# A change to a kernel

A Trainium2 kernel in Tile for eight cores. Each change is traced through the code before it is run; then its result is given, and at the end why.

## The inputs

From the reference program:

~~~python
kernel_name = 'mk_conv_preact_d2_conv_nhwc768_c8d5a5'
~~~

The reference program's inputs, by name, type and shape, before any split over the cores:

~~~text
x: bfloat16 [4, 32, 32, 768]
L0_conv_Wq: bfloat16 [768, 768]
L0_conv_bq: bfloat16 [768]
L0_conv_Wk: bfloat16 [768, 768]
L0_conv_bk: bfloat16 [768]
L0_conv_Wv: bfloat16 [768, 768]
L0_conv_bv: bfloat16 [768]
L0_conv_Wp: bfloat16 [768, 768]
L0_conv_bp: bfloat16 [768]
L0_conv_rel_h: bfloat16 [63, 64]
L0_conv_rel_w: bfloat16 [63, 64]
L1_conv_qkv_w: bfloat16 [2304, 768]
L1_conv_out_w: bfloat16 [768, 768]
~~~

## The kernel

This version passes the check below.

~~~python
from contextlib import ExitStack
import numpy as np
import ml_dtypes
import concourse.tile as tile
from concourse import bass, mybir
from concourse.libnrt import PhysicalAddress, get_dma_mask_from_physical, logical_to_physical_core_id
BF = mybir.dt.bfloat16
F32 = mybir.dt.float32
ALU = mybir.AluOpType
ACTF = mybir.ActivationFunctionType
ENG = mybir.EngineType
C = 768
NC = 6
HD = 64
OWN, HALO = 512, 96
MY = OWN + HALO
T = 1024
BIG = -30000.0
BIGD = 2.0 ** 60
def input_shard_spec():
    return {}
def _slot_rows(h):
    if h == 0:
        return list(range(32))
    return list(range(16, 32)) + [13, 14, 15] + list(range(0, 13))
def _tables():
    sel_h = np.zeros((2, 63, 1024), np.float32)
    for h in range(2):
        rho = _slot_rows(h)
        for s in range(32):
            for j in range(32):
                sel_h[h, rho[s] - rho[j] + 31, s * 32 + j] = 1
    sel_w = np.zeros((63, 1024), np.float32)
    for s in range(32):
        for j in range(32):
            sel_w[s - j + 31, s * 32 + j] = 1
    onehot = np.zeros((64, 1024), np.float32)
    for s in range(32):
        for w in range(32):
            onehot[s, s * 32 + w] = 1
            onehot[32 + w, s * 32 + w] = 1
    mask = np.zeros((2, 64, 512), np.float32)
    for h in range(2):
        rho = _slot_rows(h)
        for s in range(16):
            ci = min(max(rho[s], 3), 28)
            for w in range(32):
                cj = min(max(w, 3), 28)
                for j in range(32):
                    if abs(rho[j] - ci) > 3:
                        mask[h, j, s * 32 + w] = BIG
                    if abs(j - cj) > 3:
                        mask[h, 32 + j, s * 32 + w] = BIG
    ind = np.zeros((768, 32), np.float32)
    ind[np.arange(768), np.arange(768) // 24] = 1
    return sel_h, sel_w, onehot, mask, ind
def kernel(tc, ins, outs):
    nc = tc.nc
    out = outs[0].rearrange("b h w c -> (b h w) c")
    xf = ins["x"].rearrange("b h w c -> (b h w) c")
    bf = lambda a: np.ascontiguousarray(a).astype(ml_dtypes.bfloat16)
    sel_h, sel_w, onehot, mask, ind = _tables()
    selh_d = nc.inline_tensor(bf(sel_h), "c_selh")
    selw_d = nc.inline_tensor(bf(sel_w), "c_selw")
    oh_d = nc.inline_tensor(bf(onehot), "c_oh")
    mask_d = nc.inline_tensor(bf(mask), "c_mask")
    ident_d = nc.inline_tensor(bf(np.eye(128)), "c_ident")
    half = ind[0:384, 0:16]
    avg_d = nc.inline_tensor(bf((half @ half.T).reshape(3, 128, 384).transpose(1, 0, 2)), "c_avg")
    ones_np = np.ones((128, 2, 64), np.float32)
    ones_np[96:, 1] = 0
    ones_d = nc.inline_tensor(bf(ones_np), "c_ones")
    gather = [nc.dram_tensor(f"gather_buf{i}", [8, n, C], BF) for i, n in enumerate((128, 128, 128, 64, 64))]
    pid = nc.partition_id(engines=[ENG.SP, ENG.Activation])
    h = pid % 2
    G = [list(range(8))]
    with ExitStack() as es:
        con = es.enter_context(tc.sbuf_pool(name="con", bufs=1))
        ident = con.tile([128, 128], BF, name="ident")
        ones = con.tile([128, 2, 64], BF, name="ones")
        avg = con.tile([128, 3, 384], BF, name="avg")
        bq_b = con.tile([128, 3], BF, name="bq_b")
        bk_b = con.tile([128, 3], BF, name="bk_b")
        bp_b = con.tile([128, 6], BF, name="bp_b")
        bvl = con.tile([128, 6], BF, name="bvl")
        bias_f = con.tile([128, 12], F32, name="bias_f")
        eps = con.tile([128, 1], F32, name="eps")
        flg = con.tile([128, 36], F32, name="flg")
        tiny = con.tile([128, 1], F32, name="tiny")
        zt = con.tile([128, 288], BF, name="zt")
        xT = con.tile([128, NC, T], BF, name="xT")
        wp = con.tile([128, NC, C], BF, name="wp")
        OT = con.tile([128, 3, T], BF, name="OT")
        OTr = [con.tile([128, OWN], BF, name=f"OTr{p}") for p in range(3)]
        OTh = [con.tile([128, HALO], BF, name=f"OTh{p}") for p in range(3)]
        wtall = con.tile([128, 8, 6, 384], BF, name="wtall")
        st_mine = [con.tile([128, 3, 2], F32, name=f"st_mine{i}") for i in range(2)]
        st_peer = [con.tile([128, 3, 2], F32, name=f"st_peer{i}") for i in range(2)]
        cc = es.enter_context(tc.collective(
            replica_groups=G, sems=15,
            shared_outs=[t[:] for t in OTr + OTh] + [wtall[:], st_peer[0][:], st_peer[1][:]] + [g[:, :, :] for g in gather]))
        S_W, S_O, S_ST, S_G, S_H = 0, 1, 4, 6, 11
        def arm_info(arm, to):
            r = arm.logical % 8
            tp = logical_to_physical_core_id(arm.logical - r + to, arm.node_id_4)
            pa = PhysicalAddress.from_phys(tp)
            mask_ = get_dma_mask_from_physical(int(arm) % 128, tp)
            return dict(pid=pa.pnc, routing_id=pa.rid, dma_engine_mask=mask_), bin(mask_).count("1")
        ei = 0
        def evac(out_, in_, bias=None, scale=None, eng=None):
            nonlocal ei
            if eng is None:
                eng = "va"[ei % 2] if not (bias is not None and scale is not None) else "v"
                ei += 1
            if eng == "v":
                if bias is None and scale is None:
                    nc.vector.tensor_copy(out_, in_)
                elif scale is None:
                    nc.vector.tensor_scalar(out_, in_, bias, None, ALU.add)
                elif bias is None:
                    nc.vector.tensor_scalar(out_, in_, scale, None, ALU.mult)
                else:
                    nc.vector.tensor_scalar(out_, in_, bias, scale, ALU.add, ALU.mult)
            else:
                if bias is None:
                    if scale is None:
                        nc.scalar.copy(out_, in_)
                    else:
                        nc.scalar.mul(out_, in_, scale)
                else:
                    nc.scalar.activation(out_, in_, ACTF.Identity, bias=bias)
        def mm64(o, lhsT, rhs, start, stop, **kw):
            m = o.shape[0]
            for a in range(0, m, 64):
                b = min(a + 64, m)
                nc.tensor.matmul(o[a:b], lhsT=lhsT[:, a:b], rhs=rhs, start=start, stop=stop, **kw)
        def bank():
            return psm.tile([128, 512], F32, name="pa", tag="a")
        def bank2():
            return psm.tile([128, 2, 512], F32, name="pss", tag="s")
        def bank_o():
            return psm.tile([128, 512], F32, name="po", tag="o")
        keep = es.enter_context(ExitStack())
        sb0 = keep.enter_context(tc.sbuf_pool(name="sb0", bufs=1))
        QA = sb0.tile([128, 6, T], BF, name="QA")
        KA = sb0.tile([128, 6, T], BF, name="KA")
        VA = sb0.tile([128, 8, 384], BF, name="VA")
        sbp = keep.enter_context(tc.sbuf_pool(name="sbp", bufs=4))
        tr = keep.enter_context(ExitStack())
        sbx = tr.enter_context(tc.sbuf_pool(name="sbx", bufs=1))
        xn = sbx.tile([128, NC, T], BF, name="xn")
        wq = sbx.tile([128, NC, 384], BF, name="wq")
        wk = sbx.tile([128, NC, 384], BF, name="wk")
        wv = sbx.tile([128, NC, 384], BF, name="wv")
        wnat = sbx.tile([128, 3, C], BF, name="wnat")
        wts = sbx.tile([128, 6, 384], BF, name="wts")
        Rh = sbx.tile([128, 32, 32], BF, name="Rh")
        Rw = sbx.tile([128, 32, 32], BF, name="Rw")
        selh = sbx.tile([63, 1024], BF, name="selh")
        selw = sbx.tile([63, 1024], BF, name="selw")
        relh = sbx.tile([63, 2, 64], BF, name="relh")
        relw = sbx.tile([63, 2, 64], BF, name="relw")
        xnat = [sbx.tile([128, C], BF, name=f"xnat{t}") for t in range(8)]
        nc.gpsimd.memset(zt[:], 0.0)
        with tc.manual_schedule(engines={ENG.SP, ENG.Activation, ENG.Pool}):
            nc.scalar.dma_start(out=ident[:], in_=ident_d[:, :])
            nc.gpsimd.dma_start(out=ones[:], in_=ones_d[:, :, :])
            for arm in tc.SwitchCoreId([ENG.SP, ENG.Activation], n=128):
                r = arm.logical % 8
                rows = [r // 2 * 32 + q for q in _slot_rows(r % 2)]
                for t in range(8):
                    eng = nc.sync if t % 2 else nc.scalar
                    rt = rows[4 * t:4 * t + 4]
                    k0 = 0
                    while k0 < 4:
                        k1 = k0 + 1
                        while k1 < 4 and rt[k1] == rt[k1 - 1] + 1:
                            k1 += 1
                        eng.dma_start(out=xnat[t][32 * k0:32 * k1, :], in_=xf[32 * rt[k0]:32 * (rt[k0] + k1 - k0), :])
                        k0 = k1
            nc.scalar.preload_act_table_set("natural_log_exp_and_others")
            for i in range(2):
                nc.gpsimd.dma_start(out=relw[:, i, :], in_=ins["L0_conv_rel_w"][:, :])
                nc.gpsimd.dma_start(out=relh[:, i, :], in_=ins["L0_conv_rel_h"][:, :])
            nc.gpsimd.dma_start(out=selw[:], in_=selw_d[:, :])
            nc.gpsimd.dma_start(out=avg[:], in_=avg_d[:, :, :])
            nc.sync.dma_start(out=selh[:], in_=selh_d[bass.ds(h, 1), :, :].rearrange("o p f -> (o p) f"))
            wsl = lambda n: ins[n][:, bass.ds(h * 384, 384)].rearrange("(c p) f -> p c f", p=128)
            nc.sync.dma_start(out=wq[:], in_=wsl("L0_conv_Wq"))
            for arm in tc.SwitchCoreId([ENG.SP], n=128):
                r = arm.logical % 8
                if r < 6:
                    srcw = ins["L1_conv_qkv_w"][r * 384:(r + 1) * 384, :]
                else:
                    srcw = ins["L1_conv_out_w"][(r - 6) * 384:(r - 5) * 384, :]
                nc.sync.dma_start(out=wnat[:], in_=srcw.rearrange("(b p) d -> p b d", p=128))
            nc.sync.dma_start(out=wk[:], in_=wsl("L0_conv_Wk"))
            nc.sync.dma_start(out=wv[:], in_=wsl("L0_conv_Wv"))
            for par in range(2):
                o = KA[:].rearrange("p (a b) t -> p a b t", b=2)[64 * (1 - par):64 * (1 - par) + 64, :, par, :]
                for a in range(3):
                    nc.sync.dma_start(out=o[:, a, :], in_=oh_d[:, :])
            wpr = ins["L0_conv_Wp"]
            nc.sync.dma_start(out=wp[:, 0:3, :], in_=wpr[bass.ds(h * 384, 384), :].rearrange("(c p) f -> p c f", p=128))
            nc.sync.dma_start(out=wp[:, 3:6, :], in_=wpr[bass.ds(384 - h * 384, 384), :].rearrange("(c p) f -> p c f", p=128))
            with nc.allow_non_contiguous_dma("small bias loads"):
                vec = lambda n, o, l: ins[n][bass.ds(o, l)].rearrange("(c p) -> p c", p=128)
                nc.scalar.dma_start(out=bq_b[:], in_=vec("L0_conv_bq", h * 384, 384))
                nc.scalar.dma_start(out=bk_b[:], in_=vec("L0_conv_bk", h * 384, 384))
                nc.sync.dma_start(out=bvl[:, 0:3], in_=vec("L0_conv_bv", h * 384, 384))
                nc.sync.dma_start(out=bvl[:, 3:6], in_=vec("L0_conv_bv", 384 - h * 384, 384))
                nc.gpsimd.dma_start(out=bp_b[:], in_=ins["L0_conv_bp"].rearrange("(c p) -> p c", p=128))
        nc.gpsimd.memset(eps[:], 1e-5)
        nc.gpsimd.memset(flg[:], 0.0)
        nc.gpsimd.memset(tiny[:], 1.0 / BIGD)
        class Norm:
            def __init__(self, name, n, c0):
                self.n, self.c0 = n, c0
                self.hl = con.tile([128, 2, n, 2], BF, name=f"hl{name}")
                self.g = con.tile([128, n, 2], F32, name=f"g{name}")
                self.t = con.tile([128, n], F32, name=f"t{name}")
                self.r = con.tile([128, n], F32, name=f"r{name}")
                self.nb = con.tile([128, n], F32, name=f"nb{name}")
            def sums(self, ps, src):
                hl = self.hl
                nc.vector.tensor_copy(hl[:, 0], src)
                nc.vector.tensor_sub(hl[:, 1], src, hl[:, 0])
                for co in range(self.n):
                    near = [(k, ci) for k in range(2) for ci in range(self.n) if ci // 3 == co // 3 and abs(ci - co) < 2]
                    for k, ci in near:
                        mm64(ps[:, co, :], avg[:, ci % 3, co % 3 * 128:(co % 3 + 1) * 128], hl[:, k, ci, :], (k, ci) == near[0], (k, ci) == near[-1], skip_group_check=True)
            def rstd(self):
                g, t, r = self.g, self.t, self.r
                nc.vector.tensor_mul(t[:], g[:, :, 0], g[:, :, 0])
                nc.vector.tensor_sub(t[:], g[:, :, 1], t[:])
                nc.scalar.activation(t[:], t[:], ACTF.Ln, bias=eps[:])
                nc.scalar.activation(r[:], t[:], ACTF.Exp, scale=-0.5)
                nc.vector.scalar_tensor_tensor(self.nb[:], g[:, :, 0], -1.0, r[:], ALU.mult, ALU.mult)
            def scale(self, c):
                k = c - self.c0
                return self.r[:, k:k + 1], self.nb[:, k:k + 1]
        n0 = Norm("n0", 6, 0)
        ms = es.enter_context(ExitStack())
        ps0 = ms.enter_context(tc.psum_pool(name="ps0", bufs=1))
        sb_sq = ms.enter_context(tc.sbuf_pool(name="sbsq", bufs=8))
        ms.enter_context(tc.manual_schedule(engines={ENG.PE, ENG.DVE, ENG.Activation}))
        xps = [[ps0.tile([128, 2, 512], BF, name=f"xps{hf}{j}") for j in range(3)] for hf in range(2)]
        csum = ps0.tile([128, 6, 2], F32, name="csum")
        nc.tensor.matmul(csum[:].rearrange("p c k -> p (c k)"), lhsT=zt[:, 0:128], rhs=zt[:, 0:12], start=True, stop=False, skip_group_check=True)
        xsq = [sb_sq.tile([128, C], BF, name="xsq") for _ in range(8)]
        def x_sums(t):
            for c in range(NC):
                cs = slice(c * 128, c * 128 + 128)
                nc.tensor.matmul(csum[:, c, 0:1], lhsT=xnat[t][:, cs], rhs=ones[:, 0, 0:1], start=False, stop=t == 7, skip_group_check=True)
                nc.tensor.matmul(csum[:, c, 1:2], lhsT=xsq[t][:, cs], rhs=ones[:, 0, 0:1], start=False, stop=t == 7, skip_group_check=True)
        for t in range(8):
            nc.vector.tensor_mul(xsq[t][:], xnat[t][:], xnat[t][:])
        for hf in range(2):
            for t in range(4 * hf, 4 * hf + 4):
                for c in range(NC):
                    nc.tensor.transpose(xps[hf][c // 2][:, c % 2, (t % 4) * 128:(t % 4 + 1) * 128], xnat[t][:, c * 128:(c + 1) * 128], ident[:])
                if t:
                    x_sums(t - 1)
            for j in range(3):
                nc.scalar.copy(xT[:, 2 * j:2 * j + 2, hf * 512:hf * 512 + 512], xps[hf][j][:])
        x_sums(7)
        gps = ps0.tile([128, 6, 2], F32, name="gps")
        n0.sums(gps, csum[:])
        nc.vector.tensor_scalar(n0.g[:], gps[:], 1.0 / (24 * T), None, ALU.mult)
        n0.rstd()
        for c in range(NC):
            sc, sh = n0.scale(c)
            if c in (1, 4):
                nc.scalar.activation(xn[:, c, :], xT[:, c, :], ACTF.Identity, bias=sh, scale=sc)
            else:
                nc.vector.tensor_scalar(xn[:, c, :], xT[:, c, :], sc, sh, ALU.mult, ALU.add)
        nc.vector.tensor_copy(bias_f[:, 0:3], bq_b[:])
        nc.vector.tensor_copy(bias_f[:, 3:6], bk_b[:])
        ms.close()
        psx = es.enter_context(ExitStack())
        psm = psx.enter_context(tc.psum_pool(name="psm", bufs=2, reuse_waits="tile"))
        def gather_weights():
            for c in range(NC):
                ps = psm.tile([128, 384], BF, name="pswt", tag="o")
                for b in range(3):
                    nc.tensor.transpose(ps[:, b * 128:(b + 1) * 128], wnat[:, b, c * 128:(c + 1) * 128], ident[:])
                evac(wts[:, c, :], ps[:])
            return cc.remote_dma_broadcast_einops(
                wtall[:].rearrange("p r c f -> p r (c f)"), wts[:].rearrange("p c f -> p (c f)"),
                remote_sem=cc.sems[S_W], repeat="R p f -> S p R f")
        late = [None]
        def qk_half(w, p, i, dst, bias0, scale, ps=None):
            if ps is None:
                ps = bank()[:]
            for c in range(NC):
                mm64(ps, w[:, c, p * 128:(p + 1) * 128], xn[:, c, i * 512:(i + 1) * 512], c == 0, c == NC - 1)
            for par in range(2):
                pr = slice(64 * par, 64 * par + 64)
                evac(dst[pr, 2 * p + par, i * 512:(i + 1) * 512], ps[pr, :], bias_f[pr, bias0 + p:bias0 + p + 1], scale, late[0])
        def v_tile(t):
            ps = bank()
            for c in range(NC):
                mm64(ps[:, 0:384], xn[:, c, t * 128:(t + 1) * 128], wv[:, c, :], c == 0, c == NC - 1)
            evac(VA[:, t, :], ps[:, 0:384])
        def rel_bias(p, i, ps=None):
            if ps is None:
                ps = bank()[:]
            pq = ps.rearrange("p (s w) -> p s w", w=32)
            for k in range(32):
                for par in range(2):
                    src = slice(64 * par, 64 * par + 64)
                    d0 = 64 * (1 - par)
                    q = QA[:, 2 * p + par, i * 512:(i + 1) * 512].rearrange("p (s w) -> p s w", w=32)
                    nc.tensor.matmul(pq[d0 + 32:d0 + 64, :, k], lhsT=Rw[src, k, :], rhs=q[src, :, k], start=True, stop=True, skip_group_check=True)
                    if k % 2 == 0:
                        s = k // 2
                        nc.tensor.matmul(pq[d0:d0 + 32, s, :], lhsT=Rh[src, 16 * i + s, :], rhs=q[src, s, :], start=True, stop=True, skip_group_check=True)
            for par in range(2):
                d = slice(64 * (1 - par), 64 * (1 - par) + 64)
                evac(QA[d, 2 * p + par, i * 512:(i + 1) * 512], ps[d, :], eng=late[0])
        t2 = bank2()
        qk_half(wq, 0, 1, QA, 0, None, t2[:, 0, :])
        qk_half(wk, 0, 0, KA, 3, 0.125)
        for sel, rel, R in ((selw, relw, Rw), (selh, relh, Rh)):
            for i in range(2):
                ps = bank_o()
                mm64(ps[:], rel[:].rearrange("t i c -> t (i c)"), sel[:, i * 512:(i + 1) * 512], True, True)
                evac(R[:].rearrange("p s j -> p (s j)")[:, i * 512:(i + 1) * 512], ps[:])
        rel_bias(0, 1, bank_o()[:])
        qk_half(wk, 0, 1, KA, 3, 0.125)
        inc_w = gather_weights()
        def inverse(pd, dst, fcol):
            nc.vector.tensor_scalar(dst, pd, BIGD, None, ALU.min, ALU.max, accum_out=flg[:, 2 * fcol:2 * fcol + 1])
            nc.scalar.activation(dst, dst, ACTF.Ln, bias=tiny[:])
            nc.scalar.activation(dst, dst, ACTF.Exp, scale=-1.0, accum_out=flg[:, 2 * fcol + 1:2 * fcol + 2])
        def bias_p():
            bps = psm.tile([128, 6], F32, name="psbp", tag="a")
            for m in range(NC):
                for c in range(NC):
                    nc.tensor.matmul(bps[:, m:m + 1], lhsT=wp[:, c, m * 128:(m + 1) * 128], rhs=bvl[:, c:c + 1], start=c == 0, stop=c == NC - 1)
            nc.vector.tensor_add(bias_f[:, 6:12], bps[:], bp_b[:])
        L1 = {}
        def open_l1():
            tr.close()
            sb1 = keep.enter_context(tc.sbuf_pool(name="sb1", bufs=1, reuse_waits="tile"))
            QA1 = L1["QA1"] = sb1.tile([128, 12, OWN], BF, name="QA1")
            KA1 = L1["KA1"] = sb1.tile([128, 12, 640], BF, name="KA1")
            VA1 = L1["VA1"] = sb1.tile([128, 5, 768], BF, name="VA1")
            L1["x1"] = sb1.tile([128, NC, MY], BF, name="x1")
            L1["x1n"] = sb1.tile([128, NC, 640], BF, name="x1n")
            nc.gpsimd.memset(L1["x1n"][:, :, MY:640], 0.0)
            nc.gpsimd.memset(KA1[:, :, MY:640], 0.0)
            for par in range(2):
                pr = slice(64 * (1 - par), 64 * (1 - par) + 64)
                for a in range(6):
                    nc.sync.dma_start(out=QA1[pr, 2 * a + par, :], in_=mask_d[bass.ds(h, 1), :, :].rearrange("o p f -> (o p) f"))
                    nc.sync.dma_start(out=KA1[pr, 2 * a + par, 0:MY], in_=oh_d[:, 0:MY])
        q_, k_, b_ = lambda p, i: qk_half(wq, p, i, QA, 0, None), lambda p, i: qk_half(wk, p, i, KA, 3, 0.125), rel_bias
        fill = {0: lambda: (v_tile(0), v_tile(1)), 1: lambda: v_tile(2), 2: lambda: (q_(0, 0), v_tile(3)), 3: lambda: v_tile(4),
                4: lambda: (b_(0, 0), v_tile(5)), 5: lambda: v_tile(6), 6: lambda: v_tile(7),
                8: lambda: q_(1, 1), 10: lambda: k_(1, 0), 12: lambda: b_(1, 1), 13: lambda: k_(1, 1), 18: lambda: q_(1, 0), 20: lambda: b_(1, 0),
                22: lambda: q_(2, 1), 24: lambda: k_(2, 0), 27: lambda: k_(2, 1), 29: lambda: b_(2, 1), 33: lambda: q_(2, 0), 36: lambda: b_(2, 0),
                38: open_l1, 39: bias_p}
        units = [(p, i, kt) for p in range(3) for i in (1, 0) for kt in range(8)]
        state = {}
        def l0_scores(u):
            p, i, kt = units[u]
            ps = bank2()
            for par in range(2):
                hd = 2 * p + par
                mm64(ps[:, par, :], KA[:, hd, kt * 128:(kt + 1) * 128], QA[:, hd, i * 512:(i + 1) * 512], True, True)
            pt = sbp.tile([128, 2, 512], BF, name="pt")
            nc.scalar.activation(pt[:], ps[:], ACTF.Exp)
            state[u] = pt
        def l0_av(u):
            p, i, kt = units[u]
            pt = state.pop(u)
            if kt == 0:
                state["po"] = bank_o()
                state["acc"] = sbp.tile([128, 2, 512], BF, name="acc", bufs=2)
                state["p0"] = pt
            po, acc = state["po"], state["acc"]
            for par in range(2):
                hd = 2 * p + par
                nc.tensor.matmul(po[64 * par:64 * par + 64, :], lhsT=VA[:, kt, hd * 64:hd * 64 + 64], rhs=pt[:, par, :], start=kt == 0, stop=kt == 7, skip_group_check=True)
            if kt == 1:
                nc.vector.tensor_add(acc[:], state["p0"][:], pt[:])
            elif kt > 1:
                nc.vector.tensor_add(acc[:], acc[:], pt[:])
            if kt == 7:
                return lambda: l0_norm(p, i, po, acc)
        def l0_norm(p, i, po, acc):
            pd = bank()
            for par in range(2):
                nc.tensor.matmul(pd[64 * par:64 * par + 64, :], lhsT=ones[:, 0, :], rhs=acc[:, par, :], start=True, stop=True)
            rec = sbp.tile([128, 512], F32, name="rec", bufs=2)
            inverse(pd[:], rec[:], 2 * p + i)
            nc.vector.tensor_mul(OT[:, p, i * 512:(i + 1) * 512], po[:], rec[:])
            for arm in tc.SwitchCoreId([ENG.Pool], n=128):
                r = arm.logical % 8
                to, n = arm_info(arm, r ^ 1)
                if i:
                    sends = [(512, 512, 0)] if r % 2 == 0 else [(608, 416, 0), (512, 96, 416)]
                else:
                    sends = [(416, 96, 0)] if r % 2 == 0 else [(0, 96, 0)]
                dst, sem = (OTr[p], cc.sems[S_O + p]) if i else (OTh[p], cc.sems[S_H + p])
                for a, ln, d in sends:
                    cc.remote_dma(dst[:, d:d + ln], OT[:, p, a:a + ln], remote_sem=sem, **to)
                cc.wait_inc(sem, n * (2 if i and r % 2 == 0 else 1), acquire=[dst[:]])
        pend = {}
        nu = len(units)
        for u in range(nu):
            l0_scores(u)
            if u >= 2:
                nx = l0_av(u - 2)
                if nx:
                    pend[u + 1] = nx
            if u in pend:
                pend.pop(u)()
            late[0] = "v" if u >= 16 else None
            if u in fill:
                fill[u]()
        x1, x1n, QA1, KA1, VA1 = (L1[k] for k in ("x1", "x1n", "QA1", "KA1", "VA1"))
        cc.wait_inc(cc.sems[S_W], inc_w, acquire=[wtall[:]])
        pa, ph = [None] * 6, [None] * 6
        early = (0, 3, 1, 4, 5)
        def main_only(ms):
            for m in ms:
                mm64(pa[m], ident[:], xT[:, m, 0:OWN], True, False, skip_group_check=True)
                for c in early:
                    src = OT[:, c, 0:OWN] if c < 3 else OTr[c - 3][:, 0:OWN]
                    mm64(pa[m], wp[:, c, m * 128:(m + 1) * 128], src, False, False, skip_group_check=True)
        def halo_only(ms, bank_):
            mm64(bank_, zt[:, 0:128], zt[:], True, False, skip_group_check=True)
            for m in ms:
                mm64(ph[m], ident[:], xT[:, m, OWN:MY], False, False, skip_group_check=True)
                for c in (0, 3, 1, 4):
                    src = OT[:, c, OWN:MY] if c < 3 else OTh[c - 3][:]
                    mm64(ph[m], wp[:, c, m * 128:(m + 1) * 128], src, False, False, skip_group_check=True)
        ms = es.enter_context(ExitStack())
        ms.enter_context(tc.manual_schedule(engines={ENG.PE, ENG.DVE, ENG.Activation}))
        l0_av(nu - 2)
        t2 = bank2()
        pa[0], pa[1] = t2[:, 0, :], t2[:, 1, :]
        main_only([0])
        nx = l0_av(nu - 1)
        main_only([1])
        nx()
        t2 = bank2()
        pa[2], pa[3] = t2[:, 0, :], t2[:, 1, :]
        main_only([2, 3])
        n1 = [Norm(f"n1{hf}", 3, 3 * hf) for hf in range(2)]
        bn1 = con.tile([128, 6, 6], F32, name="bn1")
        mv1 = con.tile([128, 6, 2], F32, name="mv1")
        sq1 = con.tile([128, 6], F32, name="sq1")
        def exchange(hf):
            for arm in tc.SwitchCoreId([ENG.Pool], n=128):
                r = arm.logical % 8
                to, n = arm_info(arm, r ^ 1)
                cc.remote_dma(st_peer[hf][:], st_mine[hf][:], remote_sem=cc.sems[S_ST + hf], **to)
                cc.wait_inc(cc.sems[S_ST + hf], n, acquire=[st_peer[hf][:]])
        def x1_evac(m):
            nc.scalar.activation(x1[:, m, 0:OWN], pa[m], ACTF.Identity, bias=bias_f[:, 6 + m:7 + m])
        def main_last(m):
            mm64(pa[m], wp[:, 2, m * 128:(m + 1) * 128], OT[:, 2, 0:OWN], False, True, skip_group_check=True)
        for m in range(4):
            main_last(m)
        for m in (4, 5):
            pa[m] = bank()[:]
            main_only([m])
            main_last(m)
        def halos():
            for k in range(2):
                t1 = bank_o()[:, 0:3 * HALO].rearrange("p (m t) -> p m t", m=3)
                for m in range(3):
                    ph[3 * k + m] = t1[:, m, :]
                halo_only(range(3 * k, 3 * k + 3), t1.rearrange("p m t -> p (m t)"))
            for m in range(6):
                for c, src in ((2, OT[:, 2, OWN:MY]), (5, OTh[2][:])):
                    mm64(ph[m], wp[:, c, m * 128:(m + 1) * 128], src, False, c == 5, skip_group_check=True)
        for hf in range(2):
            ms_ = range(3 * hf, 3 * hf + 3)
            cs = slice(3 * hf, 3 * hf + 3)
            for m in ms_:
                nc.vector.bn_stats(bn1[:, m, :], pa[m])
            for m in ms_:
                nc.vector.bn_aggr(mv1[:, m, :], bn1[:, m, :])
            nc.vector.tensor_add(mv1[:, cs, 0], mv1[:, cs, 0], bias_f[:, 6 + 3 * hf:9 + 3 * hf])
            nc.vector.tensor_mul(sq1[:, cs], mv1[:, cs, 0], mv1[:, cs, 0])
            nc.vector.tensor_add(mv1[:, cs, 1], mv1[:, cs, 1], sq1[:, cs])
            for m in ((0, 1), (2, 3))[hf]:
                x1_evac(m)
            gps = psm.tile([128, 3, 2], F32, name="gps", tag="s")
            n1[hf].sums(gps, mv1[:, cs, :])
            nc.vector.tensor_scalar(st_mine[hf][:], gps[:], 0.5 / 24, None, ALU.mult)
            exchange(hf)
            if hf == 0:
                halos()
        for m in (4, 5):
            x1_evac(m)
        for m in range(6):
            nc.scalar.activation(x1[:, m, OWN:MY], ph[m], ACTF.Identity, bias=bias_f[:, 6 + m:7 + m])
        def x1_norm(hf):
            nc.vector.tensor_add(n1[hf].g[:], st_mine[hf][:], st_peer[hf][:])
            n1[hf].rstd()
            for c in range(3 * hf, 3 * hf + 3):
                sc, sh = n1[hf].scale(c)
                nc.vector.tensor_scalar(x1n[:, c, 0:MY], x1[:, c, :], sc, sh, ALU.mult, ALU.add)
        x1_norm(0)
        sbq = keep.enter_context(tc.sbuf_pool(name="sbq", bufs=4))
        def wblk(b, c):
            return wtall[:, b // 3, c, (b % 3) * 128:(b % 3) * 128 + 128]
        def qk_job(base, dst, scale, ps_, a, n):
            def run(ps, cs):
                for k, p in enumerate(ps_):
                    for c in cs:
                        mm64(ps[:, k * n:(k + 1) * n], wblk(base + p, c), x1n[:, c, a:a + n], c == 0, c == NC - 1, skip_group_check=True)
            def ev(ps, eng=None):
                for par in range(2):
                    pr = slice(64 * par, 64 * par + 64)
                    d = dst[:].rearrange("p (a b) t -> p a b t", b=2)[pr, ps_[0]:ps_[-1] + 1, par, a:a + n]
                    evac(d, ps[pr, 0:len(ps_) * n].rearrange("p (a t) -> p a t", a=len(ps_)), scale=scale, eng=eng)
            return run, ev
        def v_job(t, hf):
            def run(ps, cs):
                for c in cs:
                    mm64(ps[:, 0:384], x1n[:, c, t * 128:t * 128 + 128], wtall[:, 4 + hf, c, :], c == 0, c == NC - 1)
            def ev(ps, eng=None):
                evac(VA1[:, t, hf * 384:hf * 384 + 384], ps[:, 0:384], eng=eng)
            return run, ev
        first_jobs = [v_job(t, hf) for t in (0, 1, 4) for hf in range(2)]
        psx.close()
        psb = psx.enter_context(tc.psum_pool(name="psb", bufs=8, reuse_waits="tile"))
        def bank8():
            return psb.tile([128, 512], F32, name="pb")
        first = [bank8()[:] for _ in range(6)]
        for ps, (run, ev) in zip(first, first_jobs):
            run(ps, range(0, 3))
        x1_norm(1)
        for ps, (run, ev) in zip(first, first_jobs):
            run(ps, range(3, 6))
            ev(ps)
        ms.close()
        for k in range(3):
            run, ev = qk_job(6, KA1, 0.125, (2 * k, 2 * k + 1), 0, 256)
            ps = bank8()[:]
            run(ps, range(6))
            ev(ps)
        for k in range(2):
            for run, ev in (qk_job(6, KA1, 0.125, (3 * k, 3 * k + 1, 3 * k + 2), 512, 128), qk_job(0, QA1, None, (3 * k, 3 * k + 1, 3 * k + 2), 0, 128)):
                ps = bank8()[:]
                run(ps, range(6))
                ev(ps)
        halves = ((0, 1, 2), (3, 4, 5))
        def q_jobs(t):
            return [qk_job(0, QA1, None, ps_, t * 128, 128) for ps_ in halves]
        def kv_jobs(t):
            return [qk_job(6, KA1, 0.125, ps_, t * 128, 128) for ps_ in halves] + [v_job(t, hf) for hf in range(2)]
        psx.close()
        psm = psx.enter_context(tc.psum_pool(name="psm1", bufs=2, reuse_waits="tile"))
        O1 = sbq.tile([128, NC, OWN], BF, name="O1", bufs=1)
        def blocks_of(t):
            if t == 0:
                return [(0, 0, 128), (1, 0, 128), (4, 0, 96)]
            if t == 3:
                return [(3, 0, 128), (2, 0, 128), (4, 32, 96)]
            return [(t, 0, 128), (t + 1, 32, 96), (t - 1, 0, 96)]
        def l1_scores(u):
            t, p = u // 6, u % 6
            ps = bank2()
            o = 0
            for kb, q0, nq in blocks_of(t):
                for par in range(2):
                    hd = 2 * p + par
                    mm64(ps[:, par, o:o + nq], KA1[:, hd, kb * 128:kb * 128 + 128], QA1[:, hd, t * 128 + q0:t * 128 + q0 + nq], True, True)
                o += nq
            pt = sbq.tile([128, 2, 352], BF, name="pt1")
            nc.scalar.activation(pt[:, :, 0:o], ps[:, :, 0:o], ACTF.Exp)
            state[u] = pt
        def l1_av(u):
            t, p = u // 6, u % 6
            pt = state.pop(u)
            if p % 2 == 0:
                state["po"] = bank_o()
            po, pd = state["po"][:].rearrange("p (k a q) -> k p a q", k=2, a=2)[0], state["po"][:].rearrange("p (k a q) -> k p a q", k=2, a=2)[1]
            bl = blocks_of(t)
            for dst, w in ((po, lambda kb, hd: VA1[:, kb, hd * 64:hd * 64 + 64]), (pd, lambda kb, hd: ones[:, kb // 4, :])):
                o = 0
                for bi, (kb, q0, nq) in enumerate(bl):
                    for par in range(2):
                        nc.tensor.matmul(dst[64 * par:64 * par + 64, p % 2, q0:q0 + nq], lhsT=w(kb, 2 * p + par), rhs=pt[:, par, o:o + nq], start=bi == 0, stop=bi == len(bl) - 1, skip_group_check=True)
                    o += nq
            if p % 2 == 1:
                rec = sbp.tile([128, 512], F32, name="rec", bufs=2)
                inverse(state["po"][:, 256:512], rec[:, 0:256], 6 + 3 * t + p // 2)
                nc.vector.tensor_mul(O1[:, p - 1:p + 1, t * 128:(t + 1) * 128], po, rec[:, 0:256].rearrange("p (a q) -> p a q", a=2))
        def send_out(ot, n, row, i):
            sem, buf = cc.sems[S_G + i], gather[i]
            for arm in tc.SwitchCoreId([ENG.Pool, ENG.SP, ENG.Activation], n=128):
                r = arm.logical % 8
                if r:
                    to, _ = arm_info(arm, 0)
                    cc.remote_dma(buf[r, :, :], ot, remote_sem=sem, **to)
                else:
                    base = arm.logical
                    me = int(arm) % 128
                    cnt = sum(bin(get_dma_mask_from_physical(logical_to_physical_core_id(base + q, arm.node_id_4), me)).count("1") for q in range(1, 8))
                    nc.scalar.dma_start(out=out[row:row + n, :], in_=ot)
                    cc.wait_inc(sem, cnt, acquire=[buf[:, :, :]])
                    v = out.rearrange("(r a) c -> r (a c)", r=8)[1:8, row * C:(row + n) * C]
                    nc.sync.dma_start(out=v.rearrange("r (s x) -> s r x", s=16), in_=buf[1:8, :, :].rearrange("r a c -> r (a c)").rearrange("r (s x) -> s r x", s=16))
        def l1_out(t):
            ot = sbq.tile([128, C], BF, name="ot", bufs=3)
            pss = [bank(), bank()]
            for cs in (range(0, 3), range(3, 6)):
                for hf in range(2):
                    ps = pss[hf]
                    for c in cs:
                        mm64(ps[:, 0:384], O1[:, c, t * 128:(t + 1) * 128], wtall[:, 6 + hf, c, :], c == 0, c == 5, skip_group_check=True)
                    if cs[0] == 0:
                        for k in range(3):
                            mm64(ps[:, k * 128:(k + 1) * 128], x1[:, 3 * hf + k, t * 128:(t + 1) * 128], ident[:], False, False, skip_group_check=True)
            for hf in range(2):
                evac(ot[:, hf * 384:(hf + 1) * 384], pss[hf][:, 0:384], eng="va"[hf])
            send_out(ot[:], 128, t * 128, t)
        def l1_out_last(t):
            pss = [bank(), bank()]
            for cs in (range(0, 3), range(3, 6)):
                for k in range(2):
                    ps = pss[k]
                    tok = slice(t * 128 + 64 * k, t * 128 + 64 * k + 64)
                    for c in cs:
                        for hf in range(2):
                            nc.tensor.matmul(ps[64 * hf:64 * hf + 64, 0:384], lhsT=O1[:, c, tok], rhs=wtall[:, 6 + hf, c, :], start=c == 0, stop=c == 5, skip_group_check=True)
                    if cs[0] == 0:
                        for j in range(3):
                            for hf in range(2):
                                nc.tensor.matmul(ps[64 * hf:64 * hf + 64, j * 128:(j + 1) * 128], lhsT=x1[:, 3 * hf + j, tok], rhs=ident[:], start=False, stop=False, skip_group_check=True)
            for k in range(2):
                ot = sbq.tile([64, C], BF, name="otl", bufs=2)
                for hf in range(2):
                    evac(ot[:, hf * 384:(hf + 1) * 384], pss[k][64 * hf:64 * hf + 64, 0:384], eng="va"[hf])
                send_out(ot[:], 64, t * 128 + 64 * k, t + k)
        todo = {0: kv_jobs(2) + q_jobs(1), 1: kv_jobs(3) + q_jobs(2), 2: q_jobs(3)}
        for u in range(24):
            l1_scores(u)
            if u >= 2:
                l1_av(u - 2)
            t = u // 6
            if todo.get(t):
                run, ev = todo[t].pop(0)
                ps = bank()[:]
                run(ps, range(6))
                ev(ps, "v")
            if u % 6 == 2 and u > 6:
                l1_out(t - 1)
        l1_av(22)
        l1_av(23)
        l1_out_last(3)
~~~

## The check

Each version is built for the chip and then run in the instruction-level simulator with its race detector on. The run must end, and the outputs must be finite and agree with the reference within bounds. A version can fail by a data race, a semaphore race, a deadlock, NaN or inf, wrong values, a read of memory that it has not written, or a refusal by the build. The simulator fills memory that was never written with NaN and refuses most reads of bytes that still belong to an earlier tile. Tile gives a tile its slot at its first write; tiles of one tag take their slots in the order in which the code first writes them, while other ready work may be reordered; a deadlock over slots is found when the kernel is built.

## Change 1, to the kernel above

~~~diff
--- before.py
+++ after.py
@@ -214,32 +214,33 @@
         nc.gpsimd.memset(flg[:], 0.0)
         nc.gpsimd.memset(tiny[:], 1.0 / BIGD)
         class Norm:
-            def __init__(self, name, n, c0):
-                self.n, self.c0 = n, c0
-                self.hl = con.tile([128, 2, n, 2], BF, name=f"hl{name}")
+            def __init__(self, name, n, c0, num):
+                self.n, self.c0, self.num = n, c0, float(num)
+                self.hl = con.tile([128, n, 2, 2], BF, name=f"hl{name}")
                 self.g = con.tile([128, n, 2], F32, name=f"g{name}")
                 self.t = con.tile([128, n], F32, name=f"t{name}")
                 self.r = con.tile([128, n], F32, name=f"r{name}")
                 self.nb = con.tile([128, n], F32, name=f"nb{name}")
-            def sums(self, ps, src):
+            def sums(self, ps, src, dst):
                 hl = self.hl
-                nc.vector.tensor_copy(hl[:, 0], src)
-                nc.vector.tensor_sub(hl[:, 1], src, hl[:, 0])
+                nc.vector.tensor_copy(hl[:, :, :, 0], src)
+                nc.vector.tensor_sub(hl[:, :, :, 1], src, hl[:, :, :, 0])
                 for co in range(self.n):
-                    near = [(k, ci) for k in range(2) for ci in range(self.n) if ci // 3 == co // 3 and abs(ci - co) < 2]
-                    for k, ci in near:
-                        mm64(ps[:, co, :], avg[:, ci % 3, co % 3 * 128:(co % 3 + 1) * 128], hl[:, k, ci, :], (k, ci) == near[0], (k, ci) == near[-1], skip_group_check=True)
+                    near = [ci for ci in range(self.n) if ci // 3 == co // 3 and abs(ci - co) < 2]
+                    for ci in near:
+                        mm64(ps[:, co].rearrange("p a b -> p (a b)"), avg[:, ci % 3, co % 3 * 128:(co % 3 + 1) * 128], hl[:, ci].rearrange("p a b -> p (a b)"), ci == near[0], ci == near[-1], skip_group_check=True)
+                nc.vector.tensor_reduce(dst, ps[:], mybir.AxisListType.X, ALU.add)
             def rstd(self):
-                g, t, r = self.g, self.t, self.r
+                g, t, r, num = self.g, self.t, self.r, self.num
                 nc.vector.tensor_mul(t[:], g[:, :, 0], g[:, :, 0])
-                nc.vector.tensor_sub(t[:], g[:, :, 1], t[:])
-                nc.scalar.activation(t[:], t[:], ACTF.Ln, bias=eps[:])
+                nc.vector.scalar_tensor_tensor(t[:], g[:, :, 1], num, t[:], ALU.mult, ALU.subtract)
+                nc.scalar.activation(t[:], t[:], ACTF.Ln, bias=eps[:], scale=num ** -2)
                 nc.scalar.activation(r[:], t[:], ACTF.Exp, scale=-0.5)
-                nc.vector.scalar_tensor_tensor(self.nb[:], g[:, :, 0], -1.0, r[:], ALU.mult, ALU.mult)
+                nc.vector.scalar_tensor_tensor(self.nb[:], g[:, :, 0], -1.0 / num, r[:], ALU.mult, ALU.mult)
             def scale(self, c):
                 k = c - self.c0
                 return self.r[:, k:k + 1], self.nb[:, k:k + 1]
-        n0 = Norm("n0", 6, 0)
+        n0 = Norm("n0", 6, 0, 24 * T)
         ms = es.enter_context(ExitStack())
         ps0 = ms.enter_context(tc.psum_pool(name="ps0", bufs=1))
         sb_sq = ms.enter_context(tc.sbuf_pool(name="sbsq", bufs=8))
@@ -255,18 +256,24 @@
                 nc.tensor.matmul(csum[:, c, 1:2], lhsT=xsq[t][:, cs], rhs=ones[:, 0, 0:1], start=False, stop=t == 7, skip_group_check=True)
         for t in range(8):
             nc.vector.tensor_mul(xsq[t][:], xnat[t][:], xnat[t][:])
-        for hf in range(2):
-            for t in range(4 * hf, 4 * hf + 4):
-                for c in range(NC):
-                    nc.tensor.transpose(xps[hf][c // 2][:, c % 2, (t % 4) * 128:(t % 4 + 1) * 128], xnat[t][:, c * 128:(c + 1) * 128], ident[:])
-                if t:
-                    x_sums(t - 1)
-            for j in range(3):
-                nc.scalar.copy(xT[:, 2 * j:2 * j + 2, hf * 512:hf * 512 + 512], xps[hf][j][:])
-        x_sums(7)
-        gps = ps0.tile([128, 6, 2], F32, name="gps")
-        n0.sums(gps, csum[:])
-        nc.vector.tensor_scalar(n0.g[:], gps[:], 1.0 / (24 * T), None, ALU.mult)
+        def x_transposes(t):
+            hf = t // 4
+            for c in range(NC):
+                nc.tensor.transpose(xps[hf][c // 2][:, c % 2, (t % 4) * 128:(t % 4 + 1) * 128], xnat[t][:, c * 128:(c + 1) * 128], ident[:])
+            if t % 4 == 3:
+                for j in range(3):
+                    nc.scalar.copy(xT[:, 2 * j:2 * j + 2, hf * 512:hf * 512 + 512], xps[hf][j][:])
+        for t in range(4):
+            x_transposes(t)
+            x_sums(t)
+        for t in range(4, 8):
+            x_sums(t)
+        gps = ps0.tile([128, 6, 2, 2], F32, name="gps")
+        for t in range(4, 6):
+            x_transposes(t)
+        n0.sums(gps, csum[:], n0.g[:])
+        for t in range(6, 8):
+            x_transposes(t)
         n0.rstd()
         for c in range(NC):
             sc, sh = n0.scale(c)
@@ -329,8 +336,9 @@
         rel_bias(0, 1, bank_o()[:])
         qk_half(wk, 0, 1, KA, 3, 0.125)
         inc_w = gather_weights()
-        def inverse(pd, dst, fcol):
+        def inverse_a(pd, dst, fcol):
             nc.vector.tensor_scalar(dst, pd, BIGD, None, ALU.min, ALU.max, accum_out=flg[:, 2 * fcol:2 * fcol + 1])
+        def inverse_b(dst, fcol):
             nc.scalar.activation(dst, dst, ACTF.Ln, bias=tiny[:])
             nc.scalar.activation(dst, dst, ACTF.Exp, scale=-1.0, accum_out=flg[:, 2 * fcol + 1:2 * fcol + 2])
         def bias_p():
@@ -388,13 +396,17 @@
             elif kt > 1:
                 nc.vector.tensor_add(acc[:], acc[:], pt[:])
             if kt == 7:
-                return lambda: l0_norm(p, i, po, acc)
+                return lambda: l0_norm(p, i, po, acc), lambda: l0_norm2(p, i, po)
         def l0_norm(p, i, po, acc):
             pd = bank()
             for par in range(2):
                 nc.tensor.matmul(pd[64 * par:64 * par + 64, :], lhsT=ones[:, 0, :], rhs=acc[:, par, :], start=True, stop=True)
             rec = sbp.tile([128, 512], F32, name="rec", bufs=2)
-            inverse(pd[:], rec[:], 2 * p + i)
+            inverse_a(pd[:], rec[:], 2 * p + i)
+            state["rec"] = rec
+        def l0_norm2(p, i, po):
+            rec = state.pop("rec")
+            inverse_b(rec[:], 2 * p + i)
             nc.vector.tensor_mul(OT[:, p, i * 512:(i + 1) * 512], po[:], rec[:])
             for arm in tc.SwitchCoreId([ENG.Pool], n=128):
                 r = arm.logical % 8
@@ -414,7 +426,7 @@
             if u >= 2:
                 nx = l0_av(u - 2)
                 if nx:
-                    pend[u + 1] = nx
+                    pend[u + 1], pend[u + 2] = nx
             if u in pend:
                 pend.pop(u)()
             late[0] = "v" if u >= 16 else None
@@ -423,7 +435,9 @@
         x1, x1n, QA1, KA1, VA1 = (L1[k] for k in ("x1", "x1n", "QA1", "KA1", "VA1"))
         cc.wait_inc(cc.sems[S_W], inc_w, acquire=[wtall[:]])
         pa, ph = [None] * 6, [None] * 6
-        early = (0, 3, 1, 4, 5)
+        early = (0, 3, 1, 4)
+        def main_5(m):
+            mm64(pa[m], wp[:, 5, m * 128:(m + 1) * 128], OTr[2][:], False, False, skip_group_check=True)
         def main_only(ms):
             for m in ms:
                 mm64(pa[m], ident[:], xT[:, m, 0:OWN], True, False, skip_group_check=True)
@@ -443,13 +457,16 @@
         t2 = bank2()
         pa[0], pa[1] = t2[:, 0, :], t2[:, 1, :]
         main_only([0])
-        nx = l0_av(nu - 1)
+        nx, nx2 = l0_av(nu - 1)
         main_only([1])
         nx()
+        nx2()
         t2 = bank2()
         pa[2], pa[3] = t2[:, 0, :], t2[:, 1, :]
         main_only([2, 3])
-        n1 = [Norm(f"n1{hf}", 3, 3 * hf) for hf in range(2)]
+        for m in range(4):
+            main_5(m)
+        n1 = [Norm(f"n1{hf}", 3, 3 * hf, 48) for hf in range(2)]
         bn1 = con.tile([128, 6, 6], F32, name="bn1")
         mv1 = con.tile([128, 6, 2], F32, name="mv1")
         sq1 = con.tile([128, 6], F32, name="sq1")
@@ -468,6 +485,7 @@
         for m in (4, 5):
             pa[m] = bank()[:]
             main_only([m])
+            main_5(m)
             main_last(m)
         def halos():
             for k in range(2):
@@ -490,9 +508,8 @@
             nc.vector.tensor_add(mv1[:, cs, 1], mv1[:, cs, 1], sq1[:, cs])
             for m in ((0, 1), (2, 3))[hf]:
                 x1_evac(m)
-            gps = psm.tile([128, 3, 2], F32, name="gps", tag="s")
-            n1[hf].sums(gps, mv1[:, cs, :])
-            nc.vector.tensor_scalar(st_mine[hf][:], gps[:], 0.5 / 24, None, ALU.mult)
+            gps = psm.tile([128, 3, 2, 2], F32, name="gps", tag="s")
+            n1[hf].sums(gps, mv1[:, cs, :], st_mine[hf][:])
             exchange(hf)
             if hf == 0:
                 halos()
@@ -541,16 +558,6 @@
             run(ps, range(3, 6))
             ev(ps)
         ms.close()
-        for k in range(3):
-            run, ev = qk_job(6, KA1, 0.125, (2 * k, 2 * k + 1), 0, 256)
-            ps = bank8()[:]
-            run(ps, range(6))
-            ev(ps)
-        for k in range(2):
-            for run, ev in (qk_job(6, KA1, 0.125, (3 * k, 3 * k + 1, 3 * k + 2), 512, 128), qk_job(0, QA1, None, (3 * k, 3 * k + 1, 3 * k + 2), 0, 128)):
-                ps = bank8()[:]
-                run(ps, range(6))
-                ev(ps)
         halves = ((0, 1, 2), (3, 4, 5))
         def q_jobs(t):
             return [qk_job(0, QA1, None, ps_, t * 128, 128) for ps_ in halves]
@@ -592,8 +599,11 @@
                     o += nq
             if p % 2 == 1:
                 rec = sbp.tile([128, 512], F32, name="rec", bufs=2)
-                inverse(state["po"][:, 256:512], rec[:, 0:256], 6 + 3 * t + p // 2)
-                nc.vector.tensor_mul(O1[:, p - 1:p + 1, t * 128:(t + 1) * 128], po, rec[:, 0:256].rearrange("p (a q) -> p a q", a=2))
+                inverse_a(state["po"][:, 256:512], rec[:, 0:256], 6 + 3 * t + p // 2)
+                def finish():
+                    inverse_b(rec[:, 0:256], 6 + 3 * t + p // 2)
+                    nc.vector.tensor_mul(O1[:, p - 1:p + 1, t * 128:(t + 1) * 128], po, rec[:, 0:256].rearrange("p (a q) -> p a q", a=2))
+                return finish
         def send_out(ot, n, row, i):
             sem, buf = cc.sems[S_G + i], gather[i]
             for arm in tc.SwitchCoreId([ENG.Pool, ENG.SP, ENG.Activation], n=128):
@@ -641,19 +651,32 @@
                 for hf in range(2):
                     evac(ot[:, hf * 384:(hf + 1) * 384], pss[k][64 * hf:64 * hf + 64, 0:384], eng="va"[hf])
                 send_out(ot[:], 64, t * 128 + 64 * k, t + k)
-        todo = {0: kv_jobs(2) + q_jobs(1), 1: kv_jobs(3) + q_jobs(2), 2: q_jobs(3)}
+        kq = lambda k: qk_job(6, KA1, 0.125, (2 * k, 2 * k + 1), 0, 256)
+        kh = lambda k: qk_job(6, KA1, 0.125, halves[k], 512, 128)
+        q0 = q_jobs(0)
+        kv2, kv3, q1, q2, q3 = kv_jobs(2), kv_jobs(3), q_jobs(1), q_jobs(2), q_jobs(3)
+        def do(jobs, eng=None):
+            for run, ev in jobs:
+                ps = bank()[:]
+                run(ps, range(6))
+                ev(ps, eng)
+        do([kq(0), kh(0), q0[0]])
+        todo = {0: [kq(1)], 1: [kh(1), q0[1]], 2: [kq(2)], 3: kv2[0:2], 4: kv2[2:4], 5: q1,
+                6: kv3[0:1], 7: kv3[1:2], 8: kv3[2:3], 9: kv3[3:4], 10: q2[0:1], 11: q2[1:2], 13: q3[0:1], 16: q3[1:2]}
+        fin = {}
         for u in range(24):
             l1_scores(u)
+            if u in fin:
+                fin.pop(u)()
             if u >= 2:
-                l1_av(u - 2)
-            t = u // 6
-            if todo.get(t):
-                run, ev = todo[t].pop(0)
-                ps = bank()[:]
-                run(ps, range(6))
-                ev(ps, "v")
-            if u % 6 == 2 and u > 6:
-                l1_out(t - 1)
+                f = l1_av(u - 2)
+                if f:
+                    fin[u + 1] = f
+            do(todo.get(u, []), None if u < 6 else "v")
+            if u % 6 == 3 and u > 6:
+                l1_out(u // 6 - 1)
         l1_av(22)
-        l1_av(23)
+        fin.pop(24)()
+        f = l1_av(23)
+        f()
         l1_out_last(3)
~~~

### Trace

1. The diff, hunk by hunk.
 - `Norm`: `hl` becomes `[128, n, 2, 2]` (channel, statistic, hi/lo). `sums` issues 4-column matmuls and a `tensor_reduce` into `dst`. `rstd` works on unnormalised sums with `num`.
 - x stage: `x_transposes` split out, `x_sums(t)` moved earlier, `gps` `[128, 6, 2, 2]`; xps, csum and gps banks.
 - `inverse` split into `inverse_a` (DVE) and `inverse_b` (ACT). `l0_av` returns two callables; `state["rec"]`, `pend[u+1]`, `pend[u+2]`; tags `rec`, `o`, `a`.
 - Tail: chunk 5 leaves `early` and becomes `main_5`, reading `OTr[2]`.
 - n1: `num` 48, gps `[128, 3, 2, 2]` in tag `s`, reduced into `st_mine`.
 - Seven KA1/QA1 jobs leave pool `psb` and go through `do` and `todo` in pool `psm1`.
 - `l1_av` returns `finish`; `fin` runs it one unit later; `l1_out` moves from `u % 6 == 2` to 3.

2. `sums`, shapes. `ps[:, co].rearrange("p a b -> p (a b)")` is [128, 4] and `hl[:, ci]` is [128, 4]. Column order is (stat, hi/lo) on both sides. `tensor_reduce(dst, ps[:], X, ALU.add)` adds the innermost pair, giving [128, n, 2]. That matches `n0.g` and `st_mine[hf]`. Output and PSUM input are fp32, and VectorE may read PSUM. The order of the positional arguments (axis, then op) is settled by the builder's signature, which is left out.

3. Does `start` in one `co` spoil another? For n=6, co=0 uses ci 0,1; co=1 uses 0,1,2; co=3 uses 3,4. Each co ends before the next starts. The Trainium skill's PSUM page says that the first flag clears bits, not data, over the bank and the written quadrants. Finished columns therefore keep their sums, and the two 64-row halves of `mm64` lie in different quadrants. Closed.

4. `hl` writers: `tensor_copy(hl[:, :, :, 0], src)` and `tensor_sub(hl[:, :, :, 1], ...)` fill all 4n elements before the matmuls read them. For n0 the subtraction has one PSUM input, `csum`, and one SBUF input, within the one-PSUM-input limit of that page.

5. The algebra. With S = num·mean and Q = num·E2, t = Q·num − S² = num²·var. `Ln(scale·t + eps)` with `scale=num ** -2` gives ln(var + eps). `nb = S·(−1/num)·r` is −mean·r. For n0 num = 24576, and the old factor was 1/(24·T), the same number. For n1 the old factor was 0.5/24 per core and the two cores were added, so 48 is right; `x1_norm` still adds mine and peer. With Q near 24576, Q·num is near 6e8, comfortable in fp32. `avg` is the 0/1 group matrix, so nothing else scales. The in-place `scalar_tensor_tensor` reads and writes `t` at equal addresses. Closed.

6. The x stage on PE, in code order: transposes 0, sums 0, up to 3; then sums 4..7; transposes 4, 5; n0 matmuls; transposes 6, 7. Every t in 0..7 is transposed once and summed once, and `stop=t == 7` is still the last. Copies to `xT` come at t=3 and t=7, after all four transposes of that half. Banks: six xps of 2048 bytes, csum and gps make 8. Could transposes clear csum's bits? They write xps banks, and clearing stays in the bank written. csum's bits stay set by the opening `zt` matmul.

7. Can the new manual order hang? PE's n0 matmuls wait for DVE's `hl`, which waits for csum after sums 7, earlier on PE. DVE's `xn` waits for ACT's `xT` copies, which wait for transposes 7. Those follow matmuls needing only `hl` from DVE. ACT's copies precede `rstd` in its order, and `rstd`'s DVE part needs only the reduce. No cycle.

8. L0 deferral. `return lambda: ..., lambda: ...` is a tuple of two. Unit 7 (kt=7) is consumed at u=9: `l0_norm` runs at 10 and `l0_norm2` at 11. Middle: unit 23 at u=25, then 26 and 27. Last in the loop: unit 39 at u=41, then 42 and 43, below 48. Unit 47 is run as `nx(); nx2()`. `state["rec"]` is set and popped before the next set, eight units later; its key cannot meet integer keys.

9. Slots for that delay. Tag `o` has 2: po of units 0–7 is read until u=11, po of 8–15 is first written at u=10, the third at u=18. The fills use `bank()`, tag `a`, so they take no `o` slot. `pd` is freed by `inverse_a`. `rec` has 2 slots and one new tile every 8 units. In the tail, the second halo bank needs unit 47's po, freed by `nx2`'s multiply, ahead of the halos in DVE order. Closed.

10. `main_5`. Contributions to `pa[m]`: identity, 0, 3, 1, 4, then 5, then `main_last` with 2 and stop. For m in 0..3 `main_5` follows `main_only([2, 3])` and precedes `main_last`; for 4 and 5 it stands between. All six chunks are present once, each pa fills its own bank, and no start occurs between. `OTr[2]` is filled by the peer's send for p=2, i=1 (unit 39), and `wait_inc(..., acquire=[dst[:]])` is issued on Pool at u=43, before these reads in code. The peer's send depends on its own unit 39 only. Is `OTr[2][:]` of width OWN? Yes, 512 columns.

11. gps in tag `s`: for hf=0 it takes the slot of pa[0], pa[1], whose `bn_stats` and `x1_evac(0)`, `x1_evac(1)` come first. For hf=1 the slot of the hf=0 gps is likewise read out, by the `tensor_reduce` into `st_mine[0]`. The 48 bytes fit the existing slot.

12. Does every KA1/QA1 byte precede its score? Before the loop: kq(0) (p 0,1; tokens 0–255), kh(0) (p 0–2; 512–639), q0[0] (p 0–2).
 - u=2 needs p=2: kq(1) came at u=0.
 - u=3 needs kh(1) and q0[1], done at u=1, and kq(1).
 - u=4 and 5 need kq(2), done at u=2.
 - u=6 (t=1, blocks 1, 2, 0) needs K block 2 and q1: done at u=3 and u=5. V block 2 is done at u=4, and `l1_av(6)` runs at u=8.
 - u=12 needs K block 3 (u=6, 7) and q2[0] (u=10); u=15 needs q2[1] (u=11). V block 3 is done at u=8, 9, and `l1_av(12)` is at u=14.
 - u=18 needs q3[0] (u=13); u=21 needs q3[1] (u=16).
 V blocks 0, 1, 4 come from `first_jobs`. Nothing is missing.

13. Pools after the removal. psm1: `a` 2 banks, `s` 4, `o` 2, 8 in all. psb now writes only six tiles, so two of its banks may still carry psm history. Can a psm1 write overtake a psm read? Every KA1/QA1 job reads `x1n`, columns 0:MY normalised from `x1`, which ACT made from all pa and ph. The gps banks were reduced before the exchange those norms need. The data chain orders those readers regardless of which banks psb skipped. kq fills 2·256 = 512 columns, exactly one bank.

14. `finish`. It closes over the call's own `rec`, `po`, `p`, `t`. `l1_av(1)` at u=3 sets fin[4]; unit 11 at u=13 sets fin[14]; unit 21 at u=23 sets fin[24], popped after `l1_av(22)`; unit 23 is finished directly. At u=4 `finish` comes before `l1_av(2)` opens a new bank; at the end two `o` slots hold units 20–21 and 22–23. PE writes no more to a pair's bank after its odd unit.

15. `l1_out(0)` at u=9: unit 5 is averaged at u=7 and finished at u=8. `l1_out(1)` at 15: unit 11 finished at 14. `l1_out(2)` at 21: unit 17 finished at 20. All of `O1`'s slice is written. `pss` takes both `a` slots, and the job at u=9 before it is evacuated by DVE without needing `pss`. Local loop names `q0` in `l1_scores` and `l1_av` shadow the new list harmlessly.

16. Weighing. No step ends in a failure. The riskiest new access is the read of KA1/QA1 in `l1_scores` after the jobs moved into the loop; the `todo` table closes it, tightest at u=6 with `5: q1`. What remains open is the positional order in `tensor_reduce`. A pass is the forecast.

Verdict before the run: it passes the check (chance of passing: 88 in 100).

### Result

The version passed the check.

## Why change 1 passed

A near version read memory that it had not written, or went out of bounds:

~~~text
concourse.bass_interp.WorkerFailure: Worker process crashed during simulation: 1 (exit code 1), 2 (exit code 1), 3 (exit code 1), 4 (exit code 1), 5 (exit code 1), 6 (exit code 1), 7 (exit code 1), 8 (exit code 1)
Worker 1 raised RuntimeError: Attempt to read data for sbuf tensor O1_5813 (id: 146) accessed memory that's potentially conflicting with
- xnat5_159 (line 163, id: 52)
(The other workers' errors are in this exception's `raised`, and on stderr.)
~~~

From that version to this one:

~~~diff
--- before.py
+++ after.py
@@ -676,5 +676,6 @@
             if u % 6 == 3 and u > 6:
                 l1_out(u // 6 - 1)
-        f = l1_av(22)
+        l1_av(22)
+        fin.pop(24)()
         f = l1_av(23)
         f()
~~~

The change splits each reciprocal, so `l1_av` on an odd unit returns `finish` and the loop parks it in `fin[u + 1]`. The easiest break is at the end. `l1_av(21)` runs at u=23 and sets `fin[24]`, but the loop stops at u=23, so its `if u in fin` never reaches 24. The explicit `fin.pop(24)()` after `l1_av(22)` runs it. `l1_av(23)` returns the last `finish`, run by `f()`.

The near version had `f = l1_av(22)` instead. Unit 22 has p=4, which is even, so the call returned None; the name was then overwritten and key 24 stayed unpopped. The multiply for t=3, p=3, which writes `O1[:, 2:4, 384:512]`, was never emitted. `l1_out_last(3)` reads chunks 2 and 3 of exactly those tokens as `lhsT=O1[:, c, tok]`. The message names `O1_5813` against `xnat5_159`: bytes an earlier tile had left in that space. It names no reading instruction; the matmuls of `l1_out_last` are the likely reader. The rule, that most reads of bytes still belonging to an earlier tile are refused, comes from the check's statement and shows in the message.

The slices of `O1` for t=0, 1 and 2 are finished in the loop before `l1_out` reads them, at u=8, 14 and 20 for the last pair of t=0, 1 and 2.

On a chip. No chip run of this version is shown, and a pass in the simulator leaves that open.

The trace in hindsight. The forecast was right. Step 14 decided it: fin[24] is "popped after `l1_av(22)`", and unit 23 is finished directly.

False steps: 7, "`rstd`'s DVE part needs only the reduce": its last DVE instruction also reads `r`, which ACT's Exp writes; there is still no cycle, since PE's transposes 6 and 7 wait for neither. Step 10, "is issued on Pool at u=43": `cc.wait_inc` by default executes nothing; later reads of `OTr[2]` wait for the count it declares. Also in 10, "depends on its own unit 39 only": that slice of `OT` needs units 32 to 39.

Step 16 ranked KA1/QA1 riskiest; the near run failed at O1. Step 2 left the builder's signature open; the pass settles that `tensor_reduce` accepts that argument order. Step 5's size of Q assumes input values not printed.

To carry over. When a change parks deferred work in a table keyed by a later loop index, list the keys set in the last trips and find the line after the loop that runs each one before its output is read.
